# A change to a kernel

A Trainium2 kernel in Tile for eight cores. Each change is traced through the code before it is run; then its result is given, and at the end why.

## The inputs

From the reference program:

~~~python
kernel_name = 'mk_seq_postln_d1_jaxref_r8_2afdf5'
~~~

The reference program's inputs, by name, type and shape, before any split over the cores:

~~~text
L0_attn_mu: bfloat16 [4, 1024, 128]
L0_attn_Wq: bfloat16 [128, 128]
L0_attn_bq: bfloat16 [128]
L0_attn_Wk: bfloat16 [128, 128]
L0_attn_bk: bfloat16 [128]
L0_attn_Wv: bfloat16 [128, 128]
L0_attn_bv: bfloat16 [128]
L0_attn_Wm1: bfloat16 [256, 128]
L0_attn_bm1: bfloat16 [128]
L0_attn_Wm2: bfloat16 [128, 128]
L0_attn_bm2: bfloat16 [128]
L0_attn_Wo: bfloat16 [256, 128]
L0_attn_bo: bfloat16 [128]
L0_ffn_norm_scale: bfloat16 [128]
L0_ffn_w_router: bfloat16 [8, 128]
L0_ffn_w_up: bfloat16 [8, 512, 128]
L0_ffn_w_down: bfloat16 [8, 128, 256]
~~~

## The kernel

This version passes the check below.

~~~python
import numpy as np
import concourse.bass as bass
import concourse.tile as tile
from concourse import mybir
F32 = mybir.dt.float32
BF = mybir.dt.bfloat16
ALU = mybir.AluOpType
AF = mybir.ActivationFunctionType
SCALE = 1.0 / float(np.sqrt(128.0))
NEG = -1.0e30
EIGHT = ("core_a", "core_b", "hbm")
GROUP = [list(range(8))]
def input_shard_spec():
    return {
        "L0_attn_mu": (("core_a", "core_b"), None, None),
        "L0_ffn_w_up": (EIGHT, None, None),
        "L0_ffn_w_down": (EIGHT, None, None),
    }
def kernel(tc, ins, outs):
    nc = tc.nc
    out = outs[0]
    pid = nc.tensor.partition_id()
    h = nc.tensor.snap(pid % 2)
    mu = ins["L0_attn_mu"]
    A = lambda n: ins["L0_attn_" + n]
    Fi = lambda n: ins["L0_ffn_" + n]
    with (
        tc.sbuf_pool(name="const", bufs=1) as cp,
        tc.sbuf_pool(name="work", bufs=2) as wp,
        tc.sbuf_pool(name="work4", bufs=4) as wp4,
        tc.psum_pool(name="ps2", bufs=2) as ps2,
        tc.psum_pool(name="ps1", bufs=1) as ps1,
        tc.manual_schedule(),
    ):
        sp, pe, act, dve, pool = nc.sync, nc.tensor, nc.scalar, nc.vector, nc.gpsimd
        ct = lambda name, shape, dt=BF: cp.tile(shape, dt, name=name)
        rot = [0, 1, 2, 3]
        def mm(name, shape, dt=F32, b=None):
            if b is None:
                b = rot.pop(0)
                rot.append(b)
            return ps1.tile(shape, dt, name=name, tag=f"b{b}")
        def off(w):
            a = {0: 2, 1: 515, 2: 1, 3: 514, 4: 0}[w]
            return a + h * 514 if w % 2 == 0 else a - h * 513
        offs = [pe.snap(off(w)) for w in range(5)]
        offs_hi = [pe.snap(off(w) + 256) for w in range(5)]
        off_hi = offs_hi[0]
        moff = pe.snap(1 - h)
        mu_sb = ct("mu_sb", [128, 4, 2, 128])
        wq, wk, wv, wm2 = (ct(n, [128, 128]) for n in ("wq", "wk", "wv", "wm2"))
        wm1, wo = ct("wm1", [128, 2, 128]), ct("wo", [128, 2, 128])
        wup, wdn = ct("wup", [128, 2, 2, 128]), ct("wdn", [128, 256])
        wr, bo_row = ct("wr", [8, 128]), ct("bo_row", [1, 128])
        col = {n: ct("col_" + n, [128, 1]) for n in ("bq", "bm1", "bm2", "bv", "ns")}
        as_col = lambda v: v[:].rearrange("(p o) -> p o", o=1)
        mu_v = mu[0].rearrange("(B p r) d -> p B r d", p=128, r=2)
        sp.dma_start(out=mu_sb[:, 2:4], in_=mu_v[:, 2:4])
        sp.dma_start(out=wq[:], in_=A("Wq")[:, :])
        sp.dma_start(out=wk[:], in_=A("Wk")[:, :])
        sp.dma_start(out=mu_sb[:, 0:2], in_=mu_v[:, 0:2])
        sp.dma_start(out=wv[:], in_=A("Wv")[:, :])
        sp.dma_start(out=wm2[:], in_=A("Wm2")[:, :])
        sp.dma_start(out=wo[:], in_=A("Wo").rearrange("(t p) d -> p t d", p=128))
        sp.dma_start(out=bo_row[:], in_=A("bo")[:].rearrange("(o d) -> o d", o=1))
        sp.dma_start(out=wup[:], in_=Fi("w_up")[0].rearrange("(g p c) d -> p g c d", g=2, c=2))
        sp.dma_start(out=wdn[:], in_=Fi("w_down")[0])
        sp.dma_start(out=wm1[:], in_=A("Wm1").rearrange("(t p) d -> p t d", p=128))
        sp.dma_start(out=wr[:], in_=Fi("w_router")[:, :])
        junk = ct("junk", [128, 640])
        dve.memset(junk[:], 0.0)
        act.preload_act_table_set("exp_and_others")
        ident = ct("ident", [128, 128])
        pool.memset(ident[:], 0.0)
        pool.affine_select(out=ident[:], in_=ident[:], compare_op=ALU.not_equal, fill=1.0,
                           base=0, pattern=[[-1, 128]], channel_multiplier=1)
        X = ct("X", [128, 2 * 514])
        Xv = X[:].rearrange("d (r c) -> d r c", r=2)
        pool.memset(Xv[:, :, 0:2], 0.0)
        pool.dma_start(out=col["bq"][:], in_=as_col(A("bq")))
        pool.dma_start(out=col["bm2"][:], in_=as_col(A("bm2")))
        pool.dma_start(out=col["bv"][:], in_=as_col(A("bv")))
        f_ns = ct("f_ns", [128, 1], F32)
        mask = ct("mask", [128, 129])
        pool.memset(mask[:], 0.0)
        pool.affine_select(out=mask[:], in_=mask[:], compare_op=ALU.is_ge, fill=NEG,
                           base=0, pattern=[[-1, 129]], channel_multiplier=1)
        pool.dma_start(out=col["ns"][:], in_=as_col(Fi("norm_scale")))
        pool.dma_start(out=col["bm1"][:], in_=as_col(A("bm1")))
        mh = ct("mh", [128, 2, 1], F32)
        pool.memset(mh[:], -0.5)
        vp = ct("vp", [128, 2, 4, 129])
        pool.memset(vp[:, :, :, 128:129], 1.0)
        ones = ct("ones", [1, 128])
        pool.memset(ones[:], 1.0)
        pool.tensor_copy(f_ns[:], col["ns"][:])
        def warm(n, ap, first=0, cols=512):
            for _ in range(n):
                pe.matmul(ap[:, 0:cols], junk[:, bass.ds(first, 128)], junk[:, 0:cols], start=True, stop=True, skip_group_check=True)
        jt = mm("junkp", [128, 512])
        warm(1, jt[:], h)
        warm(1, jt[:])
        def mu_T(half):
            t = mm("tp", [128, 2, 256], BF)
            for r in range(2):
                for B in range(2):
                    pe.transpose(t[:, r, 128 * B : 128 * B + 128], mu_sb[:, 2 * half + B, r], ident[:])
            dve.tensor_copy(Xv[:, :, 2 + 256 * half : 258 + 256 * half], t[:])
        mu_T(1)
        wqkT, M, bqk, q2 = ct("wqkT", [128, 2, 128]), ct("M", [128, 128]), ct("bqk", [128, 1], F32), ct("q2", [128, 512])
        tk = mm("tp", [128, 2, 128], BF)
        pe.transpose(tk[:, 0], wq[:], ident[:])
        pe.transpose(tk[:, 1], wk[:], ident[:])
        act.copy(wqkT[:], tk[:])
        Mp = mm("Mp", [128, 512])
        warm(1, Mp[:], cols=256)
        mu_T(0)
        pe.matmul(Mp[:, 0:128], wqkT[:, 0], wqkT[:, 1], start=True, stop=True)
        pe.matmul(Mp[:, 128:129], wqkT[:, 1], col["bq"][:], start=True, stop=True)
        act.copy(M[:], Mp[:, 0:128])
        dve.tensor_copy(bqk[:], Mp[:, 128:129])
        def qmm(half):
            cs = slice(256 * half, 256 * half + 256)
            qp = mm("qp", [128, 256])
            warm(half, qp[:], cols=256)
            pe.matmul(qp[:], M[:], X[:, bass.ds(off_hi if half else offs[0], 256)], start=True, stop=True)
            if not half:
                act.activation(q2[:, cs], qp[:], AF.Identity, bias=bqk[:])
            else:
                dve.tensor_scalar(q2[:, cs], qp[:], bqk[:], None, ALU.add)
        S, M8, NM, EX, P, PT = {}, {}, {}, {}, {}, {}
        def scores(j):
            K = 128 * (j + 1)
            s = ps2.tile([128, 2, 512], F32, name="s") if j >= 2 else mm("s1", [128, 2, 256], b=2 - j)
            S[j] = s[:, :, 0:K]
            lq = q2[:, 128 * j : 128 * j + 128]
            for r in range(2):
                pe.matmul(s[:, r, 0:K], lq, Xv[:, r, 2 : 2 + K], start=(j >= 2 or r == 0), stop=False, skip_group_check=True)
                m_ap = mask[:, 0:128] if r == 0 else mask[:, bass.ds(moff, 128)]
                pe.matmul(s[:, r, K - 128 : K], ident[:], m_ap, start=False, stop=True, skip_group_check=True)
        def top8(j):
            M8[j] = wp4.tile([128, 8], F32, name="m8")
            dve.max(M8[j][:], S[j])
            NM[j] = wp4.tile([128, 1], F32, name="nm")
            dve.tensor_scalar(NM[j][:], M8[j][:, 0:1], -SCALE, None, ALU.mult)
        def expo(j):
            EX[j] = wp4.tile([128, 2, 512], BF, name="ex")
            act.activation(EX[j][:, :, 0 : 128 * (j + 1)], S[j], AF.Exp, bias=NM[j][:], scale=SCALE)
        def select(j):
            K = 128 * (j + 1)
            P[j] = wp4.tile([128, 2, 512], BF, name="p")
            dve.scalar_tensor_tensor(P[j][:, :, 0:K], S[j], M8[j][:, 7:8], EX[j][:, :, 0:K], ALU.is_ge, ALU.mult)
        def ptrans_tile(js):
            t = ps2.tile([128, 2, 2, 512], BF, name="pt", tag="s")
            for i, j in enumerate(js):
                PT["ps", j] = t[:, i]
        def ptrans_mm(j):
            for r in range(2):
                for B in range(j + 1):
                    pe.transpose(PT["ps", j][:, r, 128 * B : 128 * B + 128], P[j][:, r, 128 * B : 128 * B + 128], ident[:])
        def ptrans_ev(j):
            K = 128 * (j + 1)
            PT[j] = wp4.tile([128, 2, 512], BF, name="pT")
            dve.tensor_copy(PT[j][:, :, 0:K], PT["ps", j][:, :, 0:K])
        z, st, mv = ct("z", [128, 4, 128], F32), ct("st", [128, 4, 6], F32), ct("mv", [128, 4, 2], F32)
        L = ct("L", [128, 4, 128], F32)
        GP = {}
        def pv_mm(j):
            g = GP[j]
            n = 0
            for r in range(2):
                for B in range(j + 1):
                    pe.matmul(g, PT[j][:, r, 128 * B : 128 * B + 128], vp[:, r, B], start=(n == 0), stop=(n == 2 * j + 1))
                    n += 1
        RZ = {}
        def recips(js):
            for j in js:
                RZ[j] = wp4.tile([128, 1], F32, name="rz")
                dve.reciprocal(RZ[j][:], GP[j][:, 128:129])
        def combine_z(j):
            dve.scalar_tensor_tensor(z[:, j], GP[j][:, 0:128], RZ[j][:], L[:, j], ALU.mult, ALU.add)
        def combine_s(js):
            for j in js:
                dve.bn_stats(st[:, j], z[:, j])
            for j in js:
                dve.bn_aggr(mv[:, j], st[:, j])
        R1, R2 = ct("r1", [128, 4, 1], F32), ct("r2", [128, 4, 1], F32)
        xn, xT, wgt = ct("xn", [128, 4, 128]), ct("xT", [128, 512]), ct("wgt", [128, 4, 8])
        wgtf = ct("wgtf", [128, 2, 1], F32)
        eps_rms, eps_ln = ct("eps_rms", [128, 1], F32), ct("eps_ln", [128, 1], F32)
        pool.memset(eps_rms[:], 1e-11)
        pool.memset(eps_ln[:], 1e-5)
        def norm1_r(j0, eng):
            js = slice(j0, j0 + 2)
            if eng is act:
                act.activation(R2[:, js], mv[:, js, 1:2], AF.Ln, bias=eps_rms[:], scale=1.0 + 1e-6)
                act.activation(R2[:, js], R2[:, js], AF.Exp, scale=-0.5)
            else:
                pool.tensor_scalar(R2[:, js], mv[:, js, 1:2], 1.0 + 1e-6, 1e-11, ALU.mult, ALU.add)
                pool.tensor_tensor(R2[:, js], R2[:, js], mh[:], ALU.pow)
        def norm1_x(j0):
            for j in (j0, j0 + 1):
                dve.tensor_scalar(xn[:, j], z[:, j], mv[:, j, 0:1], R2[:, j], ALU.subtract, ALU.mult)
        sil = ct("sil", [128, 4, 512])
        def local_mm(w, j0, pre):
            pe.matmul(pre, wm1[:, 0], X[:, bass.ds(offs[0] if j0 == 0 else off_hi, 256)], start=True, stop=False, skip_group_check=True)
            o_w = offs[w] if j0 == 0 else offs_hi[w]
            pe.matmul(pre, wm1[:, 1], X[:, bass.ds(o_w, 256)], start=False, stop=True, skip_group_check=True)
        def local_act(w, n, j0, pre):
            act.activation(sil[:, w - 1 : w - 1 + n, 128 * j0 : 128 * j0 + 256], pre, AF.Silu, bias=col["bm1"][:])
        wT, w2 = ct("wT", [128, 2, 128]), ct("w2", [128, 2, 128])
        def fuse_T():
            tw = mm("tp", [128, 2, 128], BF)
            pe.transpose(tw[:, 0], wv[:], ident[:])
            pe.transpose(tw[:, 1], wm2[:], ident[:])
            act.copy(wT[:], tw[:])
        def fuse_mm():
            wf = mm("wf", [128, 2, 128])
            pe.matmul(wf[:, 0], wT[:, 0], wo[:, 1], start=True, stop=True)
            pe.matmul(wf[:, 1], wT[:, 1], wo[:, 0], start=True, stop=True)
            act.copy(w2[:, 0], wf[:, 0])
            act.mul(w2[:, 1], wf[:, 1], 0.25)
        brow = ct("brow", [1, 128])
        EV = {}
        def bias_row_mm():
            bp = EV["bp"] = mm("bp", [1, 128])
            pe.matmul(bp[:], col["bm2"][:], wo[:, 0], start=True, stop=False)
            pe.matmul(bp[:], col["bv"][:], wo[:, 1], start=False, stop=False)
            pe.matmul(bp[:], ones[:, 0:1], bo_row[:], start=False, stop=True)
        def bias_row_ev():
            act.copy(brow[:], EV["bp"][:])
        mine = ct("mine", [128, 6, 128])
        dv = wdn[:].rearrange("d (h c) -> d c h", c=2)
        def expert_up():
            tu = mm("tp", [128, 4, 128], BF)
            for i in range(4):
                pe.transpose(tu[:, i], wup[:, i // 2, i % 2], ident[:])
            act.activation(mine[:, 0:4], tu[:], AF.Copy, scale=f_ns[:])
        def expert_dn_T():
            td = EV["td"] = mm("tp", [128, 2, 128], BF)
            for c in range(2):
                pe.transpose(td[:, c], dv[:, c], ident[:])
        def expert_dn_ev():
            act.mul(mine[:, 4:6], EV["td"][:], 0.5)
        def vprime(r):
            pvp = mm("pv", [128, 4, 128], b=1 + r)
            for B in range(4):
                pe.matmul(pvp[:, B], Xv[:, r, 2 + 128 * B : 130 + 128 * B], w2[:, 0], start=(B == 0), stop=False, skip_group_check=True)
            pe.matmul(pvp[:], ones[:], brow[:].unsqueeze(1).to_broadcast([1, 4, 128]), start=False, stop=True, skip_group_check=True)
            act.copy(vp[:, r, :, 0:128], pvp[:])
        fuse_T()
        qmm(1)
        qmm(0)
        fuse_mm()
        expert_up()
        scores(3)
        bias_row_mm()
        bias_row_ev()
        rot[:] = [3, 0, 1, 2]
        expert_dn_T()
        scores(2)
        vprime(0)
        vprime(1)
        preA = [mm("pre", [128, 2, 256], b=3 * (1 - i)) for i in range(2)]
        scores(1)
        scores(0)
        top8(3)
        expo(3)
        expert_dn_ev()
        W = ct("W", [128, 8, 6, 128])
        with tc.collective(replica_groups=GROUP, shared_outs=[W[:]], sems=1) as cc:
            (recv,) = cc.sems
            inc = cc.remote_dma_broadcast_einops(W[:].rearrange("p e c d -> p e (c d)"), mine[:].rearrange("p c d -> p (c d)"),
                                                 remote_sem=recv, repeat="R p f -> S p R f")
            cc.wait_inc(recv, inc, acquire=[W[:]])
        top8(2)
        expo(2)
        top8(1)
        expo(1)
        top8(0)
        expo(0)
        act.preload_act_table_set("silu_and_others")
        warm(3, preA[0][:].rearrange("p w t -> p (w t)"))
        for i in range(2):
            for w in (1, 2):
                local_mm(2 * i + w, 2, preA[i][:, w - 1])
            local_act(2 * i + 1, 2, 2, preA[i][:])
        L_ps = mm("Lp", [128, 4, 128], b=3)
        def L_base(j0):
            pe.matmul(L_ps[:, j0 : j0 + 2], ident[:], mu_sb[:, j0 : j0 + 2, bass.ds(h, 1), :], start=True, stop=False, skip_group_check=True)
        def L_part(w, j0):
            for B in (j0 + 1, j0):
                pe.matmul(L_ps[:, B], sil[:, w, 128 * B : 128 * B + 128], w2[:, 1], start=False, stop=(w == 3), skip_group_check=True)
        def L_evac(j0):
            act.copy(L[:, j0 : j0 + 2], L_ps[:, j0 : j0 + 2])
        select(3)
        ptrans_tile((3, 2))
        ptrans_mm(3)
        select(2)
        ptrans_ev(3)
        ptrans_mm(2)
        ptrans_ev(2)
        select(1)
        select(0)
        L_base(2)
        for w in range(4):
            L_part(w, 2)
        L_evac(2)
        for j in (3, 2):
            GP[j] = mm("g", [128, 129], b=3 - j)[:]
            pv_mm(j)
            recips((j,))
            combine_z(j)
            dve.bn_stats(st[:, j], z[:, j])
        for j in (3, 2):
            dve.bn_aggr(mv[:, j], st[:, j])
        norm1_r(2, pool)
        ptrans_tile((1, 0))
        ptrans_mm(1)
        ptrans_mm(0)
        preB = ps2.tile([128, 2, 512], F32, name="preB", tag="s")
        preBv = preB[:].rearrange("p a (b t) -> p (a b) t", b=2)
        for w in range(1, 5):
            local_mm(w, 0, preBv[:, w - 1])
        local_act(1, 4, 0, preBv)
        ptrans_ev(1)
        ptrans_ev(0)
        norm1_x(2)
        g10 = mm("g", [128, 2, 129], b=2)
        GP[1], GP[0] = g10[:, 0], g10[:, 1]
        pv_mm(1)
        pv_mm(0)
        L_base(0)
        for w in range(4):
            L_part(w, 0)
        twr = mm("tp", [128, 8], BF, b=1)
        pe.transpose(twr[:], wr[:], ident[0:8, 0:8])
        wrT = ct("wrT", [128, 8])
        act.activation(wrT[:], twr[:], AF.Copy, scale=f_ns[:])
        def norm1_b(j0):
            js = slice(j0, j0 + 2)
            pool.tensor_scalar(R1[:, js], mv[:, js, 1:2], 0.25, 2.5e-6, ALU.mult, ALU.add)
            pool.tensor_tensor(R1[:, js], R1[:, js], mh[:], ALU.pow)
        def x_T(j0, eng):
            xt = mm("tp", [128, 256], BF, b=0 if j0 else None)
            for i in range(2):
                pe.transpose(xt[:, 128 * i : 128 * i + 128], xn[:, j0 + i], ident[:])
            (act.copy if eng is act else dve.tensor_copy)(xT[:, 128 * j0 : 128 * j0 + 256], xt[:])
        def route(j0):
            lg = mm("lg", [128, 512], b=1 if j0 else None)[:, 0:16].rearrange("p (j e) -> p j e", j=2)
            for i in range(2):
                j = j0 + i
                pe.matmul(lg[:, i], xT[:, 128 * j : 128 * j + 128], wrT[:], start=True, stop=True)
            l8 = wp.tile([128, 2, 8], F32, name="l8")
            for i in range(2):
                dve.max(l8[:, i], lg[:, i])
            nb = wp.tile([128, 2, 1], F32, name="nb")
            th = wp.tile([128, 2, 8], F32, name="th")
            for i in range(2):
                dve.tensor_scalar(nb[:, i], l8[:, i, 0:1], l8[:, i, 1:2], -0.5, ALU.add, ALU.mult)
                act.activation(th[:, i], lg[:, i], AF.Tanh, bias=nb[:, i])
            mk = wp.tile([128, 2, 8], F32, name="mk")
            dve.tensor_tensor(mk[:], lg[:], l8[:, :, 1:2].to_broadcast([128, 2, 8]), ALU.is_ge)
            def fin():
                if j0 == 2:
                    dve.scalar_tensor_tensor(wgtf[:], th[:, :, 0:1], 1.0, mk[:, :, 0:1], ALU.add, ALU.mult)
                dve.scalar_tensor_tensor(wgt[:, j0 : j0 + 2], th[:], 1.0, mk[:], ALU.add, ALU.mult)
            return fin
        y, SG, XW, HH, DG, XP, GT = {}, {}, {}, {}, {}, {}, {}
        def gates(j0, q, junk_n=0):
            xs = xT[:, 128 * j0 : 128 * j0 + 256]
            gp = GT[j0, q] = ps2.tile([128, 2, 2, 256], F32, name="s")
            warm(junk_n, gp[:, 0].rearrange("p c t -> p (c t)"))
            for i in range(2):
                for c in range(2):
                    pe.matmul(gp[:, i, c], W[:, 2 * q + i, 2 + c], xs, start=True, stop=True)
        def silu(j0, q):
            SG[j0, q] = ct(f"sg{j0}{q}", [128, 2, 2, 256])
            act.activation(SG[j0, q][:], GT[j0, q][:], AF.Silu)
        def diag(j0, q):
            dg = DG[j0, q] = ct(f"dg{j0}{q}", [128, 2, 2, 128])
            for i in range(2):
                if (j0, q, i) == (2, 0, 0):
                    for k in range(2):
                        dve.tensor_scalar(dg[:, i, k], ident[:], wgtf[:, k, 0:1], None, ALU.mult)
                    continue
                wv_ = wgt[:, j0 : j0 + 2, 2 * q + i : 2 * q + i + 1].to_broadcast([128, 2, 128])
                pool.affine_select(out=dg[:, i], in_=wv_, compare_op=ALU.is_equal, fill=0.0,
                                   base=0, pattern=[[0, 2], [-1, 128]], channel_multiplier=1)
        def weigh(j0, q):
            xp = XP[j0, q] = mm("xp", [128, 2, 256])
            for i in range(2):
                for k in range(2):
                    pe.matmul(xp[:, i, 128 * k : 128 * k + 128], xn[:, j0 + k], DG[j0, q][:, i, k], start=True, stop=True)
        def weigh_evac(j0, q, eng):
            XW[j0, q] = wp.tile([128, 2, 256], BF, name="xw")
            (act.copy if eng is act else dve.tensor_copy)(XW[j0, q][:], XP[j0, q][:])
        def ups(j0, q):
            for i in range(2):
                up = mm("up", [128, 2, 256])
                for c in range(2):
                    pe.matmul(up[:, c], W[:, 2 * q + i, c], XW[j0, q][:, i], start=True, stop=True)
                HH[j0, q, i] = wp4.tile([128, 2, 256], BF, name="hh")
                dve.tensor_tensor(HH[j0, q, i][:], up[:], SG[j0, q][:, i], ALU.mult)
        def ups_slot(j0, q, k):
            ts = slice(128 * k, 128 * k + 128)
            up = mm("up", [128, 2, 2, 128])
            for i in range(2):
                for c in range(2):
                    pe.matmul(up[:, i, c], W[:, 2 * q + i, c], XW[j0, q][:, i, ts], start=True, stop=True)
            t = HH["slot", k] = wp4.tile([128, 2, 2, 128], BF, name="hh")
            dve.tensor_tensor(t[:], up[:], SG[j0, q][:, :, :, ts], ALU.mult)
        def downs_slot(j0, q, k):
            for i in range(2):
                for c in range(2):
                    pe.matmul(y[j0][:, k], HH["slot", k][:, i, c], W[:, 2 * q + i, 4 + c],
                              start=False, stop=(i == 1 and c == 1), skip_group_check=True)
        def downs(j0, q):
            if q == 0:
                y[j0] = Y[:, j0 : j0 + 2]
            n = 0
            for k in range(2):
                for i in range(2):
                    for c in range(2):
                        pe.matmul(y[j0][:, k], HH[j0, q, i][:, c, 128 * k : 128 * k + 128], W[:, 2 * q + i, 4 + c],
                                  start=(q == 0 and n == 0), stop=(q == 3 and i == 1 and c == 1), skip_group_check=True)
                        n += 1
        o = ct("o", [128, 4, 128])
        every = {j0: ct(f"every{j0}", [128, 2, 8, 128]) for j0 in (0, 2)}
        out_v = out.rearrange("b (B p r) d -> p B b (r d)", p=128, r=2)
        z2, st2, mv2, r3 = ct("z2", [128, 4, 128], F32), ct("st2", [128, 4, 6], F32), ct("mv2", [128, 4, 2], F32), ct("r3", [128, 4, 1], F32)
        def norm2_z(j):
            dve.scalar_tensor_tensor(z2[:, j], z[:, j], R1[:, j], y[j // 2 * 2][:, j % 2], ALU.mult, ALU.add)
        def norm2_s(j):
            dve.bn_stats(st2[:, j], z2[:, j])
        def norm2_a(j):
            dve.bn_aggr(mv2[:, j], st2[:, j])
        def norm2_o(j):
            dve.tensor_scalar(o[:, j], z2[:, j], mv2[:, j, 0:1], r3[:, j], ALU.subtract, ALU.mult)
        x_T(2, dve)
        L_evac(0)
        finA = route(2)
        gates(2, 0)
        silu(2, 0)
        gates(2, 1)
        recips((1, 0))
        combine_z(1)
        combine_z(0)
        finA()
        rot[:] = [3, 1, 2]
        diag(2, 0)
        combine_s((1, 0))
        diag(2, 1)
        norm1_r(0, pool)
        weigh(2, 0)
        weigh_evac(2, 0, dve)
        silu(2, 1)
        gates(2, 2)
        silu(2, 2)
        norm1_x(0)
        diag(2, 2)
        diag(2, 3)
        Y = mm("y", [128, 4, 128], b=0)
        steps = [(j0, q) for j0 in (2, 0) for q in range(4)]
        with tc.collective(replica_groups=GROUP, shared_outs=[every[2][:], every[0][:]], sems=4) as cc:
            incs = {}
            def send(j):
                incs[j] = cc.remote_dma_broadcast_einops(every[j // 2 * 2][:, j % 2], o[:, j], remote_sem=cc.sems[j], repeat="R p f -> S p R f")
            def take(j):
                e = every[j // 2 * 2][:, j % 2]
                cc.wait_inc(cc.sems[j], incs[j], acquire=[e])
                sp.dma_start(out=out_v[:, j], in_=e.rearrange("p (b r) d -> p b (r d)", r=2))
            for n, (j0, q) in enumerate(steps):
                if n + 1 < len(steps):
                    weigh(*steps[n + 1])
                if n < 7:
                    ups(j0, q)
                else:
                    ups_slot(j0, q, 0)
                    ups_slot(j0, q, 1)
                if n + 1 < len(steps):
                    weigh_evac(*steps[n + 1], dve if n == 0 else act)
                if n + 3 < len(steps):
                    gates(*steps[n + 3])
                    silu(*steps[n + 3])
                if n == 0:
                    x_T(0, act)
                    finB = route(0)
                    finB()
                    for q_ in range(4):
                        diag(0, q_)
                    norm1_b(2)
                    norm1_b(0)
                if n > 0:
                    downs(*steps[n - 1])
                if n == 4:
                    for f in (norm2_z, norm2_s, norm2_a):
                        f(2)
                        f(3)
                    pool.tensor_scalar(r3[:, 2:4], mv2[:, 2:4, 1:2], 1e-5, None, ALU.add)
                    pool.tensor_tensor(r3[:, 2:4], r3[:, 2:4], mh[:], ALU.pow)
                if n == 5:
                    for j in (2, 3):
                        norm2_o(j)
                        send(j)
            act.preload_act_table_set("natural_log_exp_and_others")
            take(2)
            take(3)
            for j in (0, 1):
                downs_slot(0, 3, j)
            for j in (0, 1):
                for f in (norm2_z, norm2_s, norm2_a):
                    f(j)
                act.activation(r3[:, j], mv2[:, j, 1:2], AF.Ln, bias=eps_ln[:])
                act.activation(r3[:, j], r3[:, j], AF.Exp, scale=-0.5)
            for j in (0, 1):
                norm2_o(j)
                send(j)
            take(0)
            take(1)
~~~

## The check

Each version is built for the chip and then run in the instruction-level simulator with its race detector on. The run must end, and the outputs must be finite and agree with the reference within bounds. A version can fail by a data race, a semaphore race, a deadlock, NaN or inf, wrong values, a read of memory that it has not written, or a refusal by the build. The simulator fills memory that was never written with NaN and refuses most reads of bytes that still belong to an earlier tile. Tile gives a tile its slot at its first write; tiles of one tag take their slots in the order in which the code first writes them, while other ready work may be reordered; a deadlock over slots is found when the kernel is built.

## Change 1, to the kernel above

~~~diff
--- before.py
+++ after.py
@@ -131,7 +131,7 @@
         S, M8, NM, EX, P, PT = {}, {}, {}, {}, {}, {}
         def scores(j):
             K = 128 * (j + 1)
-            s = ps2.tile([128, 2, 512], F32, name="s") if j >= 2 else mm("s1", [128, 2, 256], b=2 - j)
+            s = ps2.tile([128, 2, 512], F32, name="s") if j >= 2 else mm("s1", [128, 2, 256], b=0 if j else 2)
             S[j] = s[:, :, 0:K]
             lq = q2[:, 128 * j : 128 * j + 128]
             for r in range(2):
@@ -220,15 +220,14 @@
             pe.matmul(wf[:, 1], wT[:, 1], wo[:, 0], start=True, stop=True)
             act.copy(w2[:, 0], wf[:, 0])
             act.mul(w2[:, 1], wf[:, 1], 0.25)
-        brow = ct("brow", [1, 128])
+        brow = ct("brow", [128, 128])
         EV = {}
-        def bias_row_mm():
-            bp = EV["bp"] = mm("bp", [1, 128])
-            pe.matmul(bp[:], col["bm2"][:], wo[:, 0], start=True, stop=False)
-            pe.matmul(bp[:], col["bv"][:], wo[:, 1], start=False, stop=False)
-            pe.matmul(bp[:], ones[:, 0:1], bo_row[:], start=False, stop=True)
-        def bias_row_ev():
-            act.copy(brow[:], EV["bp"][:])
+        def bias_row():
+            bp = mm("bp", [128, 128])
+            pe.matmul(bp[:], col["bm2"][:].to_broadcast([128, 128]), wo[:, 0], start=True, stop=False)
+            pe.matmul(bp[:], col["bv"][:].to_broadcast([128, 128]), wo[:, 1], start=False, stop=False)
+            pe.matmul(bp[:], ones[:], bo_row[:], start=False, stop=True)
+            act.copy(brow[:], bp[:])
         mine = ct("mine", [128, 6, 128])
         dv = wdn[:].rearrange("d (h c) -> d c h", c=2)
         def expert_up():
@@ -245,8 +244,7 @@
         def vprime(r):
             pvp = mm("pv", [128, 4, 128], b=1 + r)
             for B in range(4):
-                pe.matmul(pvp[:, B], Xv[:, r, 2 + 128 * B : 130 + 128 * B], w2[:, 0], start=(B == 0), stop=False, skip_group_check=True)
-            pe.matmul(pvp[:], ones[:], brow[:].unsqueeze(1).to_broadcast([1, 4, 128]), start=False, stop=True, skip_group_check=True)
+                pe.matmul(pvp[:, B], Xv[:, r, 2 + 128 * B : 130 + 128 * B], w2[:, 0], start=True, stop=True)
             act.copy(vp[:, r, :, 0:128], pvp[:])
         fuse_T()
         qmm(1)
@@ -254,16 +252,15 @@
         fuse_mm()
         expert_up()
         scores(3)
-        bias_row_mm()
-        bias_row_ev()
         rot[:] = [3, 0, 1, 2]
         expert_dn_T()
-        scores(2)
         vprime(0)
         vprime(1)
-        preA = [mm("pre", [128, 2, 256], b=3 * (1 - i)) for i in range(2)]
+        scores(2)
+        preA = [mm("pre", [128, 2, 256], b=(3, 1)[i]) for i in range(2)]
         scores(1)
         scores(0)
+        bias_row()
         top8(3)
         expo(3)
         expert_dn_ev()
@@ -287,7 +284,9 @@
             local_act(2 * i + 1, 2, 2, preA[i][:])
         L_ps = mm("Lp", [128, 4, 128], b=3)
         def L_base(j0):
-            pe.matmul(L_ps[:, j0 : j0 + 2], ident[:], mu_sb[:, j0 : j0 + 2, bass.ds(h, 1), :], start=True, stop=False, skip_group_check=True)
+            lp = L_ps[:, j0 : j0 + 2]
+            pe.matmul(lp, ident[:], mu_sb[:, j0 : j0 + 2, bass.ds(h, 1), :], start=True, stop=False, skip_group_check=True)
+            pe.matmul(lp, ident[:], brow[:].unsqueeze(1).to_broadcast([128, 2, 128]), start=False, stop=False, skip_group_check=True)
         def L_part(w, j0):
             for B in (j0 + 1, j0):
                 pe.matmul(L_ps[:, B], sil[:, w, 128 * B : 128 * B + 128], w2[:, 1], start=False, stop=(w == 3), skip_group_check=True)
@@ -307,7 +306,7 @@
             L_part(w, 2)
         L_evac(2)
         for j in (3, 2):
-            GP[j] = mm("g", [128, 129], b=3 - j)[:]
+            GP[j] = mm("g", [128, 129], b=j - 2)[:]
             pv_mm(j)
             recips((j,))
             combine_z(j)
@@ -354,13 +353,14 @@
             l8 = wp.tile([128, 2, 8], F32, name="l8")
             for i in range(2):
                 dve.max(l8[:, i], lg[:, i])
-            nb = wp.tile([128, 2, 1], F32, name="nb")
-            th = wp.tile([128, 2, 8], F32, name="th")
-            for i in range(2):
-                dve.tensor_scalar(nb[:, i], l8[:, i, 0:1], l8[:, i, 1:2], -0.5, ALU.add, ALU.mult)
-                act.activation(th[:, i], lg[:, i], AF.Tanh, bias=nb[:, i])
+            ls = wp.tile([128, 2, 1], F32, name="ls")
+            dve.tensor_tensor(ls[:], l8[:, :, 0:1], l8[:, :, 1:2], ALU.add)
+            dl = wp.tile([128, 2, 8], F32, name="dl")
+            dve.scalar_tensor_tensor(dl[:], ls[:].to_broadcast([128, 2, 8]), -0.5, lg[:], ALU.mult, ALU.add)
             mk = wp.tile([128, 2, 8], F32, name="mk")
             dve.tensor_tensor(mk[:], lg[:], l8[:, :, 1:2].to_broadcast([128, 2, 8]), ALU.is_ge)
+            th = wp.tile([128, 2, 8], F32, name="th")
+            act.activation(th[:], dl[:], AF.Tanh)
             def fin():
                 if j0 == 2:
                     dve.scalar_tensor_tensor(wgtf[:], th[:, :, 0:1], 1.0, mk[:, :, 0:1], ALU.add, ALU.mult)
@@ -444,21 +444,20 @@
         silu(2, 0)
         gates(2, 1)
         recips((1, 0))
-        combine_z(1)
-        combine_z(0)
         finA()
         rot[:] = [3, 1, 2]
         diag(2, 0)
-        combine_s((1, 0))
+        combine_z(1)
+        combine_z(0)
         diag(2, 1)
-        norm1_r(0, pool)
         weigh(2, 0)
         weigh_evac(2, 0, dve)
+        combine_s((1, 0))
         silu(2, 1)
         gates(2, 2)
         silu(2, 2)
-        norm1_x(0)
         diag(2, 2)
+        norm1_r(0, pool)
         diag(2, 3)
         Y = mm("y", [128, 4, 128], b=0)
         steps = [(j0, q) for j0 in (2, 0) for q in range(4)]
@@ -479,13 +478,16 @@
                     ups_slot(j0, q, 0)
                     ups_slot(j0, q, 1)
                 if n + 1 < len(steps):
-                    weigh_evac(*steps[n + 1], dve if n == 0 else act)
+                    weigh_evac(*steps[n + 1], act)
+                if n == 0:
+                    norm1_x(0)
+                if n == 1:
+                    x_T(0, act)
+                    finB = route(0)
                 if n + 3 < len(steps):
                     gates(*steps[n + 3])
                     silu(*steps[n + 3])
-                if n == 0:
-                    x_T(0, act)
-                    finB = route(0)
+                if n == 1:
                     finB()
                     for q_ in range(4):
                         diag(0, q_)
~~~

### Trace

1. Hunks in order.
- `scores`: `s1` for j=1 moves from tag b1 to b0; j=0 stays on b2.
- `brow` becomes [128,128]; `bias_row` merges matmuls and copy; `bp` is [128,128] F32 from `rot`, with column-broadcast stationary operands.
- `vprime`: bias matmul removed; each `pvp[:, B]` is a start/stop matmul.
- Main order: `scores(2)` after `vprime`; `preA` tags (b3,b1) instead of (b3,b0); `bias_row()` called after `scores(0)`.
- `L_base`: second matmul adds `brow` into `L_ps` (b3).
- `GP[j]`: j=3 on b1, j=2 on b0.
- `route`: `nb` replaced by `ls`, `dl`; one Tanh from SBUF.
- Tail order: `finA`, `diag`, `combine_z`, `combine_s`, `norm1_r` shuffled; `norm1_x(0)` leaves this block.
- Loop: `weigh_evac` always on act; `norm1_x(0)` at n=0; `x_T(0)`, `route(0)`, `finB`, `diag(0,*)`, `norm1_b` at n=1.

2. The rotation up to `bias_row`. `rot[:] = [3, 0, 1, 2]` is set after `scores(3)`. `expert_dn_T` pops 3, so `td` is on b3 and `rot` is [0,1,2,3]. `vprime` passes `b=1 + r` (b1, b2); `scores(2)` uses `ps2`; `preA` passes b=3 and b=1; `scores(1)` passes b=0; `scores(0)` passes b=2. None of these pops `rot`. `bias_row` calls `mm("bp", [128, 128])` with `b=None`, pops 0, and `bp` gets tag b0.

3. Who holds b0 then? `ps1` has `bufs=1`, so each tag has one slot. `scores(1)` wrote `s1` in b0 just before, and `S[1]` is a view of it. Its readers are `top8(1)`, `expo(1)` on act and `select(1)` on dve. `bp` is first written after `s1(j=1)` in code order, and it receives the slot only when `s1(j=1)` is released, that is after `select(1)` and `expo(1)`.

4. What is issued between `bias_row()` and those readers? The kernel runs in `tc.manual_schedule()`; what that mode does is not printed here. Two readings need testing.

5. Reading one: each engine keeps code order. The Trainium skill, page "PSUM — Partial Sum Buffer", states that the ScalarE and VectorE queues are strict FIFO and that matmuls start and complete in program order. On act the sequence is `act.copy(brow[:], bp[:])`, then `expo(3)`, `expert_dn_ev`, `expo(2)`, `expo(1)`. The copy needs the `bp` matmuls. Those need b0. b0 is released only after `expo(1)`, which stands behind the copy on act. The cycle is: copy(brow) → matmul(bp) → release of `s1(j=1)` → `expo(1)` → copy(brow). A second cycle goes through dve and pe: `select(1)` follows `ptrans_ev(3)` on dve, which needs `ptrans_mm(3)` on pe, which stands behind the `bp` matmuls.

6. Reading two: ready work may pass the blocked `bp` matmuls. Then `top8`, `expo`, `expert_dn_ev` run; `td` is released and `preA[0]` takes b3; `pvp(0)` was released by its copy, so `preA[1]` takes b1. `select(1)` needs `M8[1]`, `EX[1]` and a `p` slot; `wp4` has four, for j=3,2,1,0. It runs, b0 frees, `bp` is written, `brow` is copied, `L_base(2)` proceeds, and `GP[2]` follows on b0. Under full reordering this place resolves, so the cycle rests on the mode.

7. Does the code show which reading holds? The passing version contains allocations that arrange for the previous holder's readers to be issued before the next first write: `preA` on b3 is allocated early but first written by `warm(3, ...)` after `expert_dn_ev`; old `preA[1]` on b0 followed `bp`, already copied; old `GP[3]` on b0 followed `local_act`. The passing code also places `warm` matmuls and `preload_act_table_set` at chosen points inside `manual_schedule`, which suggests that the written order is the issue order. In the changed code `bp` is the first tile whose first write precedes, in code, the last readers of the previous holder. The builder's lines for that mode are not printed; the evidence favours reading one without proving it.

8. Other banks. `GP[3]` on b1 follows `preA[1]`, whose reader `local_act(3, 2, 2, ...)` is earlier in code. `GP[2]` on b0 follows `bp`. `g10` on b2 follows `s1(j=0)`, last read by `select(0)`. `twr` on b1 follows `GP[3]`, read by `combine_z(3)`. Each of these has its predecessor finished in code order.

9. Tail rotation. `rot[:] = [3, 1, 2]`. `weigh(2,0)` takes b3 after `L_evac(0)`; `combine_z(1)`, `combine_z(0)` release `g10` (b2) earlier. n=0: `weigh(2,1)` b1, `ups` b2 then b3; `xp(2,0)` on b3 is already evacuated. n=1: `weigh(2,2)` b1, `ups` b2, b3, `weigh_evac(2,2)`, then `x_T(0)` b1 and `lg` b2. n=2: `weigh(2,3)` b3, `ups` b1, b2; `lg` was read by `dl`, `mk`, `l8` already. n=6: `weigh(0,3)`, two `ups`; three pops on three tags. No holder is overtaken here.

10. Moved reads. `gates(*steps[n+3])` first reads `xT[:, 0:256]` at n=1 (steps[4]=(0,0)), and `x_T(0, act)` now stands just before it. `xn[:, 0:2]` comes from `norm1_x(0)` at n=0, after `norm1_r(0, pool)` and `combine_s((1,0))`. `DG[0,0]` is first read by `weigh(0,0)` at n=3, written at n=1. `R1[:, 2:4]` is read at n=4, written at n=1. `wgt[:, 2:4]` comes from `finA` before `diag(2,0)`. Every reader has its writer ahead of it.

11. Values. `vprime`: four start matmuls on disjoint columns of one bank; by the Trainium skill, page "PSUM — Partial Sum Buffer", a start clears bits and not data, and nothing accumulates afterwards, so the copy reads all four results. The bias formerly entered through `vp` and was normalised by `RZ`, giving exactly `brow` per row; adding it into `L_ps` gives the same sum. `L_base`: the start matmul sets the bits of 256 columns, the identity matmul with `brow` (N=256) accumulates on them. `bp[m, d]` sums `bm2[k]·wo[k,0,d]` for every m; `ones[:]` [1,128] with `bo_row` [1,128] gives [128,128]. `dl = -0.5·(l0+l1) + lg` equals the old Tanh argument, and has one PSUM input.

12. New operands. `col["bm2"][:].to_broadcast([128, 128])` is a stationary operand with column step 0. The Trainium skill, page "TensorE: Matmul & The Clock Gate", lists column steps from -1023 to 1024 for fast weight load, which includes 0; whether the builder accepts it is not shown, so a refusal stays a minor possibility. `brow`, `dl` add under 1 KiB per partition.

13. Weighing. Data and values hold. The serious fault is `bp` on b0 behind the live `s1(j=1)`, whose readers `expo(1)` and `select(1)` are issued after `act.copy(brow[:], bp[:])` and the `bp` matmuls. With written order kept per engine this is a slot cycle on every run, found at build. The forecast is a deadlock; a pass needs a scheduler that lets later work overtake.

Verdict before the run: it deadlocks (chance of passing: 12 in 100).

### Result

The version deadlocked.

~~~text
concourse.bass_interp.DeadlockException: Deadlock detected!
Tile bp_276 (needed by I-277, InstMatmult from kernel.py::227) is waiting for a slot of tag 'b0' of pool 'ps1' (bufs=1); all of that tag's slots are held by s1_266.
If the tiles on a line above must be live at the same time, raise bufs= for their tag or give some of them another tag.
Core 0, ins I-278, InstMatmult from kernel.py::228 deadlocked waiting for instruction I-277, InstMatmult from kernel.py::227 to start in instruction I-278
Core 0, ins I-279, InstMatmult from kernel.py::229 deadlocked waiting for instruction I-278, InstMatmult from kernel.py::228 to start in instruction I-279
Core 0, ins I-280, InstTensorCopy from kernel.py::230 deadlocked waiting for instruction I-279, InstMatmult from kernel.py::229 to complete in instruction I-280
Core 0, ins I-286, InstActivation from kernel.py::148 deadlocked waiting for instruction I-280, InstTensorCopy from kernel.py::230 to start in instruction I-286
Core 0, ins I-287, InstActivation from kernel.py::243 deadlocked waiting for instruction I-286, InstActivation from kernel.py::148 to start in instruction I-287
Core 0, ins I-292, InstRemoteDMABroadcastHostgenTriggerAnt from kernel.py::270 deadlocked waiting for instruction I-287, InstActivation from kernel.py::243 to complete in instruction I-292
Core 0, ins I-293, InstRemoteWaitInc from kernel.py::272 deadlocked waiting for instruction I-292, InstRemoteDMABroadcastHostgenTriggerAnt from kernel.py::270 to complete in instruction I-293
Core 0, ins I-299, InstActivation from kernel.py::148 deadlocked waiting for instruction I-286, InstActivation from kernel.py::148 to start in instruction I-299
Core 0, ins I-299, InstActivation from kernel.py::148 deadlocked waiting for instruction I-287, InstActivation from kernel.py::243 to start in instruction I-299
Core 0, ins I-305, InstActivation from kernel.py::148 
~~~

## Trying a fix

Step 5 found it: `bp_276` (I-277) wants `b0`, held by `s1_266`, the j=1 scores. I-280 is the `brow` copy and I-286 is `expo(3)` behind it; the message is cut at I-305. `bp` needs a bank already read: `b1`, after `pvp(0)` and before `preA[1]`.

~~~diff
--- before.py
+++ after.py
@@ -224,5 +224,5 @@
         EV = {}
         def bias_row():
-            bp = mm("bp", [128, 128])
+            bp = mm("bp", [128, 128], b=1)
             pe.matmul(bp[:], col["bm2"][:].to_broadcast([128, 128]), wo[:, 0], start=True, stop=False)
             pe.matmul(bp[:], col["bv"][:].to_broadcast([128, 128]), wo[:, 1], start=False, stop=False)
@@ -258,8 +258,8 @@
         vprime(1)
         scores(2)
-        preA = [mm("pre", [128, 2, 256], b=(3, 1)[i]) for i in range(2)]
         scores(1)
         scores(0)
         bias_row()
+        preA = [mm("pre", [128, 2, 256], b=(3, 1)[i]) for i in range(2)]
         top8(3)
         expo(3)
~~~

The `vp` copy that frees `b1` precedes `bp`, and the `brow` copy precedes the first write of `preA[1]`, so no slot wait points forward. `GP[2]` now follows `s1` of j=1 directly, after `select(1)`. The skipped pop is harmless: every later tile names its bank until `rot` is reset. The remaining risk is a fault the deadlock hid, such as the zero-step stationary operand or the reordered tail; recounting its banks finds none. Chance of passing: 87 in 100.

The patched version passed the check.

The run confirms that `bp` on `b1`, between that bank's users `pvp(0)` and `preA[1]`, clears the slot cycle; the patched version was not run on a chip. The patch cures the fault and keeps `bias_row()` after `scores(0)`. `preA[1]` now waits for the `brow` copy. The moved `preA` line was not tested alone. Calling `bias_row()` after `select(0)`, with `bp` on `b0`, also looks possible, untested.

## Why change 1 failed

The deciding rule comes from the message: a one-slot tag stays held until its tile is released, and in the printed lines an instruction on pe or act waits for earlier-written ones on its engine to start. I-305, the third activation from line 148, is `expo(1)`, a reader of `s1_266`; what it waits for is cut off. A holder's last readers must therefore not depend, through data or an engine's order, on the next tile's first write. In the original kernel `bp` drew b2, behind the `qp` of `qmm(1)`, whose reader was written earlier, and came before `scores(1)` and `scores(0)`.

On a chip. The build stops while the instructions are being ordered, so no program exists and nothing reaches a chip.

The trace in hindsight. Steps 2, 3 and 5 decided it.

Step 7 is false in "old `preA[1]` on b0 followed `bp`". The old pops run `jt` 0, `mu_T(1)` 1, `tk` 2, `Mp` 3, `mu_T(0)` 0, `fuse_T` 1, `qmm(1)` 2, `qmm(0)` 3, `wf` 0, `tu` 1, `bp` 2; old `preA[1]` followed `wf`.

Steps 4 to 7 rested on the unprinted meaning of `tc.manual_schedule()`; the message's "to start" waits support step 5 over step 6. The dve and pe cycle of step 5 is not in the printed part. The patched version keeps the broadcast stationary operand, so step 12's doubt is settled for the build and simulator.

To carry over. When a tile's first write is added, moved or given another tag under `tc.manual_schedule()`, find its tag, here by replaying the `rot` pops, and the holder of the slot that it must take. Check that none of the holder's last readers waits, through data or its engine's order, on that first write or on anything behind it. Readers written before the first write meet this; a later reader on another engine may also meet it if nothing that it needs stands behind the write.
